# A change to a kernel

A Trainium2 kernel in raw Bass. Each change is traced through the code before it is run; then its result is given, and at the end why.

## The inputs

From the reference program:

~~~python
kernel_name = 'mk_gnn_resnorm_d4_gnn_r8_47b7a5'
~~~

The reference program's inputs, by name, type and shape:

~~~text
x: float32 [12500, 64]
src: int32 [412500]
dst: int32 [412500]
edge_attr_32: float32 [412500, 32]
edge_type_64: int32 [412500]
edge_weight1: float32 [412500, 1]
L0_gnn_basis: float32 [64, 64, 64]
L0_gnn_comp: float32 [64, 64]
L0_gnn_bias: float32 [64]
L0_gnn_res_w: float32 [64, 64]
L0_gnn_res_b: float32 [64]
L0_gnn_gamma: float32 [64]
L0_gnn_beta: float32 [64]
L1_gnn_W1: float32 [64, 128]
L1_gnn_b1: float32 [128]
L1_gnn_W2: float32 [128, 64]
L1_gnn_b2: float32 [64]
L2_gnn_mW1: float32 [160, 128]
L2_gnn_mb1: float32 [128]
L2_gnn_mW2: float32 [128, 64]
L2_gnn_mb2: float32 [64]
L2_gnn_uW1: float32 [128, 128]
L2_gnn_ub1: float32 [128]
L2_gnn_uW2: float32 [128, 64]
L2_gnn_ub2: float32 [64]
~~~

## The kernel

This version passes the check below. Parts that the changes do not touch are left out, as marked.

~~~python
import numpy as np
import concourse.bass as bass
from concourse import mybir
from contextlib import ExitStack
F32 = mybir.dt.float32
I32 = mybir.dt.int32
BF16 = mybir.dt.bfloat16
ALU = mybir.AluOpType
ACT = mybir.ActivationFunctionType
AX = mybir.AxisListType
N = 12500
E = 412500
P = 128
NT = 98
NP = NT * P
LAST = N - (NT - 1) * P
K = 24
KB = 26
EB = K * P
NB = 135
NR = 64
NQ = K // 4
ACCW = NP + P
NPAD = NB * EB - E
KL = -(-E // P) - (NB - 1) * K
# ... lines 26 to 49 stand in the diff
        def sb(name, shape, dt=F32):
            return ctx.enter_context(nc.sbuf_tensor(name, shape, dt))
        def dram(name, shape, dt=F32):
            return nc.dram_tensor(name, shape, dt).ap()
        Yd = dram("Yd", (NP, NR * 64))
        Td = dram("Td", (NP, 64))
        Ud = dram("Ud", (NP, 64))
# ... lines 57 to 63 stand in the diff
        basei = sb("basei", [P, NB + 1], I32)
        basea = sb("basea", [P, NA + 1], I32)
        basef = sb("basef", [P, NA + 1])
        X = sb("X", [P, NT * 64])
        Z = sb("Z", [P, NT * 65])
        deg = sb("deg", [P, NT])
        flagi = sb("flagi", [1, 1], I32)
        pcol = sb("pcol", [P, 1])
        halfi = sb("halfi", [1, 2 * NB + 4], I32)
        slot = sb("slot", [P, NA])
# ... lines 74 to 76 left out
        acc = sb("acc", [P, ACCW])
        vb = sb("vb", [P, 10 * 128])
        wA = sb("wA", [P, 256])
        wB = sb("wB", [P, 512])
        wC = sb("wC", [P, 512])
        big = sb("big", [P, 4 * KB * P])
        G = [big[:, j * KB * P:(j + 1) * KB * P] for j in range(2)]
        OH = [big[:, (j + 2) * KB * P:(j + 3) * KB * P] for j in range(2)]
        mt = [sb(f"mt{j}", [P, MA], I32) for j in range(2)]
        ix = [sb(f"ix{j}", [P, KA], I32) for j in range(2)]
        rel = [sb(f"rel{j}", [P, K]) for j in range(2)]
        PT_ = ctx.enter_context(nc.psum_tensor("ps", [P, 4096], F32))
        PS = [PT_[:, 512 * i:512 * (i + 1)] for i in range(8)]
# ... lines 90 to 93 left out
        def bc_f(v, t=NT, f=64):
            return v.unsqueeze(2).to_broadcast([P, t, f])
        def bc_t(v, t, f):
            return v.unsqueeze(1).to_broadcast([P, t, f])
        stored = ctx.enter_context(nc.semaphore("stored"))
        DENSE = {}
        def phase(names, body):
# ... lines 101 to 107 left out
            DENSE.update({n: ctx.enter_context(nc.semaphore(n)) for n in names if n not in DENSE})
            with ExitStack() as s:
                body(DENSE, s.enter_context(nc.Block()), s)
        used = []
        GENERAL = ["sa", "sb", "st", "sv", "su", "sn", "sz", "sl", "sq", "sr", "sx", "sw", "sk"]
        def edge_phase(names, body, *swdge):
# ... lines 114 to 126 stand in the diff
                turn(2 * i + 1, 1, i)
                turn(2 * i + 2, 0, i + 1)
            turn(count - 2, 1, count // 2 - 1)
            turn(count - 1, 0, count // 2)
        def at(b, n):
            return type(b) is int and b == n
        def reg(e, v):
            return v if type(v) is int else e.snap(v)
        def chain(eng, sem):
            n = [0]
            def link(ins):
                n[0] += 1
                ins.then_inc(sem, 1)
                eng.wait_ge(sem, n[0])
# ... lines 141 to 144 left out
        def ytab(sm, block, s):
            def loc(name, shape, dt=F32):
                return s.enter_context(nc.sbuf_tensor(name, shape, dt))
# ... lines 148 to 155 left out
            R3 = [R[q][:, :].rearrange("p (r o) -> p r o", o=64) for q in range(3)]
            da, di = acc[:, 0:NCA], acc[:, NCA:2 * NCA].bitcast(I32)
            lo_, hi_ = acc[:, NCA:2 * NCA], acc[:, 2 * NCA:3 * NCA]
            d0i, df = acc[:, 2 * NCA:3 * NCA + 1].bitcast(I32), Z[:, 0:NCA + 1]
# ... lines 160 to 167 stand in the diff
                return PS[c][:, :].rearrange("p (o r) -> p r o", r=64)
            def store(e, t):
                for h in range(2):
# ... lines 171 to 175 left out
            def _(e):
                def load(g):
                    t0, n = GRP[g]
                    if g >= 2:
                        e.wait_ge(sm["sp"], 7 * (g - 1))
                    for h in (LO, HI):
                        e.dma_start(xt[g % 2][h, 0:n * P], xT[:, t0 * P:(t0 + n) * P]).then_inc(sm[f"x{g % 2}"], 16)
                for q in range(4):
                    e.dma_start(big[0:64, 2048 * q:2048 * (q + 1)], basis[:, 2048 * q:2048 * (q + 1)]).then_inc(sm[f"wq{q}"], 16)
                load(0)
# ... lines 186 to 192 stand in the diff
                e.sem_inc(sm["go"], 1)
                e.dma_start(di, dstp).then_inc(sm["d"], 16)
                e.dma_start(d0i, d0.to_broadcast([P, NCA + 1])).then_inc(sm["d"], 16)
# ... lines 196 to 202 left out
            def _(e):
                link = chain(e, sm["sp"])
                flags = chain(e, sm["fl"])
                outside = (lambda: nc.gpsimd.tensor_copy(da, di),
# ... lines 207 to 211 left out
                           lambda: nc.gpsimd.tensor_tensor(da, da, da, ALU.mult),
                           lambda: nc.gpsimd.tensor_scalar(da, da, (W / 2) ** 2, None, ALU.is_gt),
                           lambda: nc.gpsimd.tensor_scalar(lo_, lo_, -0.5, None, ALU.is_lt),
# ... lines 215 to 220 stand in the diff
                    e.wait_ge(sm[f"x{g % 2}"], 32 * (g // 2 + 1))
                    if g >= 2:
                        e.wait_ge(sm["m"], 8 * (GRP[g - 2][0] + 4))
# ... lines 224 to 227 left out
                    link(nc.gpsimd.tensor_tensor(xr[HI, a], v[HI, a], xh[HI, a], ALU.subtract))
                    link(nc.gpsimd.tensor_copy(xA[g % 2][HI, a], xr[HI, a]))
                    link(nc.gpsimd.tensor_tensor(xr[HI, a], xr[HI, a], xA[g % 2][HI, a], ALU.subtract))
# ... lines 231 to 240 stand in the diff
                for o in range(64):
                    if o % 16 == 0:
                        e.wait_ge(sm[f"wq{o // 16}"], 16)
# ... lines 244 to 262 left out
            def evac(e, par, sem, copy, tiles):
                e.wait_ge(sm["ws"], 9)
                for t in tiles:
                    for c in range(par, 8, 2):
# ... lines 267 to 270 left out
                        copy(st[u % 4][:, (c % 4) * 512:(c % 4) * 512 + 512], PS[c][:, :]).then_inc(sm[sem], 1)
            @block.vector
            def _(e):
                nc.vector.memset(ones[:, :], 1.0)
                for c in range(9):
                    if c < 8:
                        e.wait_ge(sm["w0"], c + 1)
                        nc.vector.tensor_tensor(Wt[c], wps(c), R3[0][:, :, 8 * c:8 * c + 8],
                                                ALU.subtract).then_inc(sm["w1"], 1)
                    if c:
                        o = slice(8 * c - 8, 8 * c)
                        e.wait_ge(sm["w2"], c)
                        nc.vector.tensor_tensor(Wt[c - 1][LO], Wt[c - 1][LO], R3[1][LO, :, o],
                                                ALU.subtract).then_inc(sm["w3"], 1)
                nc.vector.tensor_copy(R[2][HI, :], R[0][HI, :]).then_inc(sm["ws"], 1)
                evac(e, 0, "cv", nc.vector.tensor_copy, range(8))
# ... lines 287 to 300 stand in the diff
                nc.vector.tensor_scalar(flagi[:, :], PS[0][0:1, 0:1], float(NPA), None, ALU.subtract)
            @block.scalar
            def _(e):
                e.dma_start(cT, compT).then_inc(sm["wc"], 16)
# ... lines 305 to 310 left out
                for c in range(10):
                    if c < 8:
                        e.wait_ge(sm["we"], c + 1)
                        nc.scalar.activation(R3[0][:, :, 8 * c:8 * c + 8], wps(c), ACT.Copy).then_inc(sm["w0"], 1)
                    if 1 <= c < 9:
                        e.wait_ge(sm["w1"], c)
                        nc.scalar.activation(R3[1][:, :, 8 * c - 8:8 * c], Wt[c - 1], ACT.Copy).then_inc(sm["w2"], 1)
                    if c >= 2:
                        e.wait_ge(sm["w3"], c - 1)
                        nc.scalar.activation(R3[2][LO, :, 8 * c - 16:8 * c - 8], Wt[c - 2][LO], ACT.Copy).then_inc(sm["ws"], 1)
                evac(e, 1, "ca", lambda d, sr: nc.scalar.activation(d, sr, ACT.Copy), range(NT))
                e.wait_ge(sm["v"], 16 * len(loads))
        phase(["wq0", "wq1", "wq2", "wq3", "wc", "we", "l", "go", "v", "sl", "w0", "w1", "w2", "w3", "ws", "x0", "x1", "sp", "d", "fl", "fc", "fm", "m", "cv", "ca", "y0", "y1", "y2", "y3"], ytab)
        def typed_pass(sm, block, s):
# ... lines 325 to 351 stand in the diff
            def sync(e):
                def load(b, j):
# ... lines 354 to 375 stand in the diff
                        e.wait_ge(sm["pe"], reg(e, b))
# ... lines 377 to 398 stand in the diff
                    e.wait_ge(sm[f"m{j}"], loaded)
                    nc.vector.scalar_tensor_tensor(out=ix[j][:, :], in0=mt[j][:, 0:KA], scalar=float(NR),
                                                   in1=mt[j][:, KA:2 * KA], op0=ALU.mult, op1=ALU.add).then_inc(sm["ix"], 1)
# ... lines 402 to 406 left out
                    nc.vector.tensor_tensor(rl[j][:, :], mt[j][:, 2 * KA:3 * KA], mt[j][:, 3 * KA:3 * KA + 1].to_broadcast([P, KA]),
                                            ALU.subtract).then_inc(sm["pr"], 1)
                    e.wait_ge(sm["pr"], n)
                    nc.vector.scalar_tensor_tensor(out=two(vw[j][:, :]), in0=two(vw[j][:, :]), scalar=float(NT),
# ... lines 411 to 417 stand in the diff
                                            bc_f(vw[j][:, KA:2 * KA][:, k], m, NT), ALU.is_equal)
                    nc.vector.tensor_tensor(olo[r][:, 0:m, :], bc_t(iof[:, 0:P], m, P),
                                            bc_f(cl[j][:, KA:2 * KA][:, k], m, P), ALU.is_equal).then_inc(sm[f"gb{g}"], 1)
                def add(b, j):
                    at = e.value_load(basea[0:1, bass.ds(b, 1)], min_val=0, max_val=N)
                    dst = acc[0:65, bass.ds(at, P)]
# ... lines 424 to 526 stand in the diff
                            if c < PC_N:
                                nc.scalar.activation(wz[:, PC[c], 0:64], z3[:, PC[c], :], ACT.Copy).then_inc(sm["s1"], 1)
                            if c:
                                e.wait_ge(sm["s2"], c)
# ... lines 531 to 543 stand in the diff
                            if c >= 2:
                                e.wait_ge(sm["s5"], c - 1)
                            nc.vector.tensor_tensor(rest[c % 2], z3[:, PC[c], :], wz[:, PC[c], 0:64],
                                                    ALU.subtract).then_inc(sm["s2"], 1)
                        if c:
# ... lines 549 to 609 stand in the diff
        def choose(sm, block, fast, slow):
            engines = {"sync": block.sync, "gpsimd": block.gpsimd, "vector": block.vector,
                       "tensor": block.tensor, "scalar": block.scalar}
# ... lines 613 to 622 left out
        def general(sm, table, typed, wide, stores=0):
            F = P if wide else 65 if typed else 64
# ... lines 625 to 632 left out
            def chunks(e, f):
# ... lines 634 to 700 left out
            def vector(e):
                ready = chain(e, sm["sz"])
# ... lines 703 to 710 left out
                    def link(ins):
                        n[0] += 1
                        ins.then_inc(sm["sr"], 1)
                        e.wait_ge(sm["sr"], c * L + n[0])
# ... lines 715 to 744 left out
                def g(t):
                    e.wait_ge(sm["st"], t + (NB * K + 1))
                    dst = acc[0:F, bass.ds(t * P, P)]
# ... lines 748 to 750 left out
        PT = 14
        NPC = NT // PT
        PC = [slice(p * PT, (p + 1) * PT) for p in range(NPC)]
        def ln_vector(e, link, sm, src, d, sq, pre=None):
# ... lines 755 to 774 left out
        def dense0(sm, block, s):
            xt = OH[0][:, 0:1536].rearrange("p (a n) -> p a n", a=3)
            tr = OH[0][0:64, 1536:3072].rearrange("p (a n) -> p a n", a=3)
# ... lines 778 to 787 left out
            def at(p):
                return -(-PT * (p + 1) // 4) - 1
# ... lines 790 to 1100 left out
        def wide(sm, block, s):
# ... lines 1102 to 1117 left out
            def sync(e):
# ... lines 1119 to 1123 left out
                def load(b, j):
                    e.dma_start(dr[:, :], dstr[b].to_broadcast([HR, K * P])).then_inc(sm["dq"], 16)
                    e.dma_start(te[j][HR:P, :], efT[b].rearrange("f c n -> f (c n)")).then_inc(sm[f"f{j}"], 16)
                def turn(b, j, i):
                    if type(b) is not int or b + 2 < NB:
                        e.wait_ge(sm[f"g{j}"], 16 * K * i + 16 * K)
                        e.wait_ge(sm["rel"], reg(e, b + 1))
                        indices(b + 2, j)
                        e.wait_ge(sm["x2"], reg(e, b + 2))
                        load(b + 2, j)
# ... lines 1134 to 1143 left out
            def gpsimd(e):
                def turn(b, j, i):
                    if not at(b, 0):
                        e.wait_ge(sm["x2"], reg(e, b))
                    e.wait_ge(sm[f"m{j}"], 16 * i + 16)
                    e.sem_inc(sm["pool"], 1)
                    last, n = at(b, NB - 1), reg(e, b + 1)
                    for k in range(KL if last else K):
                        if k == 14:
                            e.wait_ge(sm["p0"], n)
                            e.sem_inc(sm["pool"], 1)
                        e.indirect_dma_start(gv[j][:, k, :], None, Pd,
                                             bass.IndirectOffsetOnAxis(ap=mt[j][:, k:k + 1], axis=0)
                                             ).then_inc(sm[f"g{j}"], 16)
                short_blocks(e, turn, NB)
            def vector(e):
                e.sem_inc(sm["x2"], 1)
                nc.vector.tensor_copy(ioP, io[:, :]).then_inc(sm["io"], 1)
# ... lines 1162 to 1191 left out
                def add(b, n):
                    at = e.value_load(basei[0:1, bass.ds(b, 1)], min_val=0, max_val=N)
                    e.wait_ge(sm["tr"], n)
                    dst = acc[:, bass.ds(at, P)]
                    nc.vector.tensor_tensor(dst, dst, turned, ALU.add).then_inc(sm["acc"], 1)
                def turn(b, j, i):
                    first, last, b = at(b, 0), at(b, NB - 1), reg(e, b)
                    n = reg(e, b + 1)
                    if not last:
                        prep(1 - j, 16 * (i + 1 + j), reg(e, b + 2), 16 * b + 32)
                    e.wait_ge(sm[f"g{j}"], 16 * K * i + 16 * (KL if last else K))
                    gather(0, j, n)
                    if last:
                        middle(0, n)
                        add_parts(b)
                        add(b - 1, b)
                        low(0, n)
                        return
                    gather(1, j, n)
                    middle(0, n)
                    gather(2, j, n)
                    if not first:
                        add_parts(b)
                    middle(1, n)
                    if not first:
                        add(b - 1, b)
                    low(0, n)
                    middle(2, n)
                    low(1, n)
                    low(2, n)
                    targets(1 - j)
# ... lines 1223 to 1228 left out
            def scalar(e):
                def load(b, j):
                    for h in range(2):
                        at = e.value_load(halfi[0:1, bass.ds(2 * b + h, 1)], min_val=0, max_val=N)
                        e.dma_start(qw[j][h][0:HR, :], Qd[bass.ds(at, HR), :]).then_inc(sm[f"f{j}"], 16)
# ... lines 1234 to 1239 left out
                def turn(b, j, i):
                    n = reg(e, b + 1)
                    high(0, n)
                    if at(b, NB - 1):
                        middle(0, n)
                        return
                    high(1, n)
                    middle(0, n)
                    high(2, reg(e, b + 2))
                    middle(1, n)
                    middle(2, n)
                    if type(b) is not int or b + 2 < NB:
                        load(b + 2, j)
# ... lines 1253 to 1255 left out
            def tensor(e):
# ... lines 1257 to 1272 left out
                    nc.tensor.transpose(turned, total[:, :], idt[:, :]).then_inc(sm["tr"], 1)
                def turn(b, j, i):
                    first, last, b = at(b, 0), at(b, NB - 1), reg(e, b)
                    nxt = 1 if at(b, NB - 2) else 0 if last else ST
                    n = reg(e, b + 1)
                    if not first:
                        turned_sum(b)
                    for q in range(1 if last else ST):
                        e.wait_ge(sm[f"o{q}"], n)
                        agg(j, q, KL if last else K)
                        if q == 0 and nxt:
                            e.wait_ge(sm[f"f{1 - j}"], 48 * (i + j) + 48)
                        if q < nxt:
                            pre(1 - j, q)
# ... lines 1287 to 1295 left out
        def dense2(sm, block, s):
# ... lines 1297 to 1305 left out
            def at(p):
                return -(-PT * (p + 1) // 4) + 2
# ... lines 1308 to 1316 left out
            def _(e):
                e.wait_ge(sm["w"], 64)
                def first(g):
# ... lines 1320 to 1326 left out
                def second(g):
# ... lines 1328 to 1366 left out
            def _(e):
                link = chain(e, sm["d"])
                def one(g):
# ... lines 1370 to 1374 left out
                    nc.vector.tensor_tensor(c[:, 0:n, 64:128], c[:, 0:n, 64:128], r, ALU.add).then_inc(sm["c1"], 1)
# ... lines 1376 to 1404 left out
                for p in range(NPC):
                    nc.vector.tensor_tensor(x3[:, PC[p], :], z3[:, PC[p], :], bc_f(st2[:, PC[p]], PT),
                                            ALU.mult).then_inc(sm["tv"], 1)
            @block.scalar
            def _(e):
                e.wait_ge(sm["w"], 64)
                def two(g):
# ... lines 1412 to 1415 left out
                    nc.scalar.activation(cT[g % 2][:, 0:n * P], PS[2 + g % 2][:, 0:n * P], ACT.Copy).then_inc(sm["c2"], 1)
# ... lines 1417 to 1423 left out
                for g in range(NG + 5):
# ... lines 1425 to 1428 left out
                    for p in range(NPC):
                        if g == at(p) + 2:
                            ln_scalar(e, sm, z3, sq3, p)
# ... lines 1432 to 1444 stand in the diff
            f"{n}{q}" for n in ("p", "x", "hi", "y", "c", "o") for q in range(3)], wide, "g0", "g1", "si")
        phase(["w", "o", "p1", "p2", "p3", "p4", "c1", "c2", "c3", "c4", "cp", "d", "v", "r", "ld", "lq",
               "sv", "tv"], dense2)
# ... lines 1448 to 1451 left out
def kernel(**inputs):
# ... lines 1453 to 1455 left out
    src, dst, typ = (_blocks(g[n], f) for n, f in (("src", np.arange(NPAD + 2 * EB) * 97 % N), ("dst", FAR),
# ... lines 1457 to 1463 left out
    base = np.zeros((1, NB + 1), np.int32)
    base[0, :NB] = g["dst"][::EB]
    base[0, NB] = N
    basa = np.full((1, NA + 1), N, np.int32)
    basa[0, :NA] = g["dst"][::KA * P]
    d0 = np.full((max((NB + 2) * K, (NA + 2) * KA) + 1,), N, np.int32)
# ... lines 1470 to 1472 left out
    arrays = {
        "x": xp.reshape(NT, P, 64).transpose(1, 0, 2).reshape(P, NT * 64),
        "xT": xp.T,
        "meta": np.concatenate([src, typ, dst, np.broadcast_to(d0b[:, None, :], (NB + 2, P, K + 1))], axis=2),
        "metaA": np.concatenate([srcA, typA, dstA, np.broadcast_to(d0a[:, None, :], (NA + 2, P, KA + 1)),
                                 _blocks(g["edge_weight1"], 0, NA, KA).view(np.int32)], axis=2),
# ... lines 1479 to 1486 stand in the diff
        "base": base,
        "basa": basa,
        "ident": np.eye(P, dtype=np.float32),
        "iota": np.tile(np.arange(P, dtype=np.float32), (P, 1)),
# ... lines 1491 to 1518 left out
~~~

## The check

Each version is built for the chip and then run in the instruction-level simulator with its race detector on. The run must end, and the outputs must be finite and agree with the reference within bounds. A version can fail by a data race, a semaphore race, a deadlock, NaN or inf, wrong values, a read of memory that it has not written, or a refusal by the build. The simulator fills memory that was never written with NaN and refuses most reads of bytes that still belong to an earlier tile.

## Change 1, to the kernel above

~~~diff
--- before.py
+++ after.py
@@ -26,24 +26,24 @@
 FAR = 1 << 20
 NCH = NB * K
 MW = 4 * K + 1
-KA = 25
+KA = 30
 NA = -(-E // (P * KA))
 LA = -(-E // P) - (NA - 1) * KA
 NPA = NA * KA * P - E
 NCA = NA * KA
 MA = 5 * KA + 1
 W = 5
-D = KA * W
+D = P
 HD = NT // 2 * D
-GN = 4
-GC = KA // GN
-GM = KA - (GN - 1) * GC
-TR = -(-KA // 3)
-RS = GM * ((W + 1) * NT + P)
+GC = 6
+GN = KA // GC
+TR = KA // 3
+TH = TR // 2
+RS = GC * ((W + 1) * NT + P)
 PC_N = 7
 GRP = [(g * 4, min(4, NT - g * 4)) for g in range((NT + 3) // 4)]
 EPS = 1e-5
-def build(nc, x, xT, meta, metaA, dstp, d0, d0s, jrow, half, dstr, wgt, efT, base, basa, ident, iota, basis, compT, l0v, res_wT,
+def build(nc, x, xT, meta, metaA, dstp, d0, half, dstr, wgt, efT, base, basa, ident, iota, basis, compT, l0v, res_wT,
           W1, l1b1, W2, l1b2, mW1, mb1, mW2, mb2, uW1, ub1, uW2, ub2, out):
     ctx = ExitStack()
     with ctx:
@@ -57,7 +57,7 @@
         Pd = dram("Pd", (NP, P))
         Qd = dram("Qd", (NP + P, P))
         Ad = dram("Ad", (NP + P, P))
-        Aj = [dram(f"Aj{j}", (NA // 2 + 1, P, 2 * HD), BF16) for j in range(2)]
+        Aj = [dram(f"Aj{j}", (NA // 2, P, 2 * HD), BF16) for j in range(2)]
         idt = sb("idt", [P, P])
         io = sb("io", [P, P])
         ones = sb("ones", [P, P])
@@ -114,13 +114,22 @@
             own = {n: ctx.enter_context(nc.semaphore(f"p{len(used)}_{n}")) for n in ("sg", "sh", "sc") + swdge}
             used.append(own)
             phase(GENERAL + names, lambda sm, block, s: body(sm | own, block, s))
-        def blocks(e, turn, count, between=None):
+        def pairs(e, turn, count, between=None):
             turn(0, 0, 0)
             if between:
                 between()
-            with e.Fori(0, count // 2, 1) as i:
-                turn(2 * i + 1, 1, i)
+            turn(1, 1, 0)
+            with e.Fori(0, count // 2 - 1, 1) as i:
                 turn(2 * i + 2, 0, i + 1)
+                turn(2 * i + 3, 1, i + 1)
+        def short_pairs(e, turn, count):
+            turn(0, 0, 0)
+            turn(1, 1, 0)
+            with e.Fori(0, count // 2 - 2, 1) as i:
+                turn(2 * i + 2, 0, i + 1)
+                turn(2 * i + 3, 1, i + 1)
+            turn(count - 2, 0, count // 2 - 1)
+            turn(count - 1, 1, count // 2 - 1)
         def short_blocks(e, turn, count):
             turn(0, 0, 0)
             with e.Fori(0, count // 2 - 1, 1) as i:
@@ -160,8 +169,8 @@
             cnt = st1[:, 0:1]
             bas = big[0:64, 0:8192].rearrange("b (o i) -> b o i", i=P)
             cT = wA[0:64, 0:64]
-            sl, sj = wB[0:D, 0:2 * NA].bitcast(I32), wB[0:D, 2 * NA:2 * NA + 1]
-            sa, sb_ = wC[0:D, 0:NA], wC[0:D, NA:2 * NA]
+            width = wC[:, 0:NA]
+            first_of = acc[:, 3 * NCA + 1:3 * NCA + 1 + NA]
             H = 2048
             LO, HI = slice(0, 64), slice(64, P)
             def wps(c):
@@ -186,7 +195,7 @@
                 load(1)
                 loads = [(pcol[:, :], iota[0:1, :].rearrange("a b -> b a")), (basea[:, :], basa.to_broadcast([P, NA + 1])),
                          (basei[:, :], base.to_broadcast([P, NB + 1])),
-                         (sl, d0s), (sj, jrow), (io[:, :], iota), (idt[:, :], ident), (halfi[:, :], half), (X[:, :], x)]
+                         (io[:, :], iota), (idt[:, :], ident), (halfi[:, :], half), (X[:, :], x)]
                 for d, sr in loads:
                     e.dma_start(d, sr).then_inc(sm["l"], 16)
                 e.wait_ge(sm["l"], 16 * len(loads))
@@ -215,6 +224,12 @@
                            lambda: nc.gpsimd.tensor_scalar(hi_, hi_, -0.5, None, ALU.is_lt),
                            lambda: nc.gpsimd.tensor_tensor(da, da, lo_, ALU.add),
                            lambda: nc.gpsimd.tensor_tensor(da, da, hi_, ALU.add),
+                           lambda: nc.gpsimd.tensor_copy(first_of, basea[:, 0:NA]),
+                           lambda: nc.gpsimd.tensor_tensor(lo_.rearrange("p (b k) -> p b k", k=KA),
+                                                           df[:, 0:NCA].rearrange("p (b k) -> p b k", k=KA),
+                                                           bc_f(first_of, NA, KA), ALU.subtract),
+                           lambda: nc.gpsimd.tensor_scalar(lo_, lo_, P - W + 0.5, None, ALU.is_gt),
+                           lambda: nc.gpsimd.tensor_tensor(da, da, lo_, ALU.add),
                            lambda: nc.gpsimd.tensor_scalar(da, da, 0.5, None, ALU.is_gt))
                 for g, (t0, n) in enumerate(GRP):
                     a = slice(0, n * P)
@@ -231,10 +246,12 @@
                     link(nc.gpsimd.tensor_copy(xB[g % 2][HI, a], xr[HI, a]))
                     if g == 4:
                         e.wait_ge(sm["d"], 32)
-                    if 4 <= g < 17:
+                        e.wait_ge(sm["go"], 1)
+                    if 4 <= g < 4 + len(outside):
                         flags(outside[g - 4]())
                 e.wait_ge(sm["fc"], 1)
                 nc.gpsimd.memset(acc[:, :], 0.0)
+                nc.gpsimd.memset(Z[:, :], 0.0)
             @block.tensor
             def _(e):
                 e.wait_ge(sm["wc"], 16)
@@ -287,14 +304,10 @@
                 e.wait_ge(sm["go"], 1)
                 link = chain(e, sm["sl"])
                 link(nc.vector.tensor_copy(basef[:, :], basea[:, :]))
-                nc.vector.scalar_tensor_tensor(out=sa, in0=sl[:, 0:NA], scalar=sj, in1=basef[0:D, 0:NA], op0=ALU.add,
-                                               op1=ALU.subtract)
-                link(nc.vector.tensor_tensor(sb_, sl[:, NA:2 * NA], sl[:, 0:NA], ALU.subtract))
-                link(nc.vector.tensor_scalar(sb_, sb_, sj, None, ALU.is_gt))
-                link(nc.vector.scalar_tensor_tensor(out=sa, in0=sa, scalar=1.0, in1=sb_, op0=ALU.add, op1=ALU.mult))
-                nc.vector.tensor_scalar(slot[0:D, :], sa, 1.0, None, ALU.subtract)
+                link(nc.vector.tensor_tensor(width, basef[:, 1:NA + 1], basef[:, 0:NA], ALU.subtract))
+                nc.vector.tensor_scalar(slot[:, :], width, pcol[:, :], None, ALU.is_gt)
                 evac(e, 0, "cv", nc.vector.tensor_copy, range(8, NT - 8))
-                e.wait_ge(sm["fl"], 13)
+                e.wait_ge(sm["fl"], 17)
                 nc.vector.tensor_reduce(cnt, da, AX.X, ALU.add).then_inc(sm["fc"], 1)
                 evac(e, 0, "cv", nc.vector.tensor_copy, range(NT - 8, NT))
                 e.wait_ge(sm["fm"], 1)
@@ -325,27 +338,27 @@
             table = Yd.rearrange("n (r o) -> (n r) o", o=64)
             def loc(name, shape, dt=F32):
                 return s.enter_context(nc.sbuf_tensor(name, shape, dt))
-            gv = [big[:, KA * 65 * j:KA * 65 * (j + 1)].rearrange("p (k f) -> p k f", f=65) for j in range(2)]
-            o0, o1 = KA * 130, KA * 130 + KA * P
+            gv = [v.rearrange("p (k f) -> p k f", f=65) for v in (big[:, 0:KA * 65], loc("gv1", [P, KA * 65])[:, :])]
+            o0, o1 = KA * 65, KA * 65 + KA * P
             oh = big[:, o0:o1].rearrange("p (k n) -> p k n", n=P)
             aj = [Z[:, 0:HD].bitcast(BF16), big[:, o1:o1 + HD].bitcast(BF16)]
-            aw = [a.rearrange("p (c k d) -> p c k d", c=NT, k=KA) for a in aj]
+            aw = [a.rearrange("p (c d) -> p c d", d=D) for a in aj]
+            pl = [loc(f"pl{j}", [1, KA], I32)[:, :] for j in range(2)]
             ring = [loc(f"ring{j}", [P, RS], BF16) for j in range(2)]
-            one = [ring[j][:, 0:GM * W * NT].rearrange("p (k v) -> p k v", v=W * NT) for j in range(2)]
-            oex = [ring[j][:, GM * W * NT:GM * (W + 1) * NT].rearrange("p (k v) -> p k v", v=NT) for j in range(2)]
-            olo = [ring[j][:, GM * (W + 1) * NT:RS].rearrange("p (k v) -> p k v", v=P) for j in range(2)]
+            one = [ring[j][:, 0:GC * W * NT].rearrange("p (k v) -> p k v", v=W * NT) for j in range(2)]
+            oex = [ring[j][:, GC * W * NT:GC * (W + 1) * NT].rearrange("p (k v) -> p k v", v=NT) for j in range(2)]
+            olo = [ring[j][:, GC * (W + 1) * NT:RS].rearrange("p (k v) -> p k v", v=P) for j in range(2)]
             rl = [loc(f"rl{j}", [P, KA]) for j in range(2)]
             cl = [loc(f"cl{j}", [P, 2 * KA], I32) for j in range(2)]
             vw = [loc(f"vw{j}", [P, 2 * KA]) for j in range(2)]
             TL = -(-LA // 3)
-            chunks = [slice(GC * g, GC * (g + 1) if g < GN - 1 else KA) for g in range(GN)]
+            chunks = [slice(GC * g, GC * (g + 1)) for g in range(GN)]
             def copied(b, t):
-                return 3 * b + t // 3 + 1
+                return TH * b + t // 2 + 1
             ag = [PS[0][0:65, P * j:P * (j + 1)] for j in range(2)]
             pw = [PS[0][:, 2 * P + KA * j:2 * P + KA * (j + 1)] for j in range(2)]
             iof = PS[1][:, 0:W * NT]
-            trip = [PT_[:, 1024 + 1536 * q:2560 + 1536 * q].rearrange("p (s x) -> p s x", s=3)[:, :, 0:W * NT].rearrange(
-                "p s (d c) -> p c s d", c=NT) for q in range(2)]
+            bank = [PS[2 + q][:, 0:W * NT].rearrange("p (d c) -> p c d", c=NT) for q in range(6)]
             wgt_ = [mt[j][:, MA - KA:MA].bitcast(F32) for j in range(2)]
             def two(v):
                 return v.rearrange("p (s k) -> p s k", k=KA)
@@ -354,22 +367,23 @@
                     e.dma_start(mt[j][:, :], metaA[b]).then_inc(sm[f"m{j}"], 16)
                 def store(b, j, i):
                     if at(b, NA - 1):
-                        e.wait_ge(sm[f"av{(TL - 1) % 3}"], copied(b, TL - 1))
+                        e.wait_ge(sm[f"av{(TL - 1) % 2}"], copied(b, TL - 1))
                     else:
-                        e.wait_ge(sm[f"av{(TR - 1) % 3}"], reg(e, copied(b, TR - 1)))
+                        e.wait_ge(sm[f"av{(TR - 1) % 2}"], reg(e, copied(b, TR - 1)))
                     e.dma_start(Aj[j][i], aj[j]).then_inc(sm[f"o{j}"], 16)
                 def turn(b, j, i):
                     if type(b) is not int or b + 2 < NA:
                         b = reg(e, b)
                         e.wait_ge(sm["pw"], reg(e, b + 1))
+                        e.wait_ge(sm["pl"], reg(e, b + 1))
                         load(b + 2, j)
                     store(b, j, i)
                 load(0, 0)
                 load(1, 1)
-                short_blocks(e, turn, NA)
+                short_pairs(e, turn, NA)
                 for j in range(2):
-                    e.wait_ge(sm[f"m{j}"], 16 * (NA // 2 + 1 - j))
-                    e.wait_ge(sm[f"o{j}"], 16 * (NA // 2 + 2 - j))
+                    e.wait_ge(sm[f"m{j}"], 16 * (NA // 2))
+                    e.wait_ge(sm[f"o{j}"], 16 * (NA // 2 + 1))
             def gpsimd(e):
                 def turn(b, j, i):
                     if not at(b, 0):
@@ -377,22 +391,22 @@
                     e.wait_ge(sm["ix"], reg(e, b + 1))
                     e.sem_inc(sm["pool"], 1)
                     first, last = at(b, 0), at(b, NA - 1)
-                    done = reg(e, 3 * b)
+                    done = reg(e, TH * b)
                     for k in range(LA if last else KA):
-                        if k == 19 and not first:
-                            e.wait_ge(sm["cm1"], done)
+                        if k == 23 and not first:
+                            e.wait_ge(sm["cm0"], done)
                             e.sem_inc(sm["pool"], 1)
                         e.indirect_dma_start(
                             gv[j][:, k, 0:64], None, table,
                             bass.IndirectOffsetOnAxis(ap=ix[j][:, k:k + 1], axis=0)).then_inc(sm[f"g{j}"], 16)
-                short_blocks(e, turn, NA)
+                short_pairs(e, turn, NA)
             def vector(e):
                 for h in range(4):
                     n = min(P, W * NT - P * h)
                     nc.vector.tensor_scalar(iof[:, P * h:P * h + n], io[:, 0:n], float(P * h), None,
                                             ALU.add).then_inc(sm["io"], 1)
-                nc.vector.memset(oex[1][:, GM - 1, :], 0.0).then_inc(sm["io"], 1)
-                nc.vector.memset(olo[1][:, GM - 1, :], 0.0).then_inc(sm["io"], 1)
+                nc.vector.memset(oex[1][:, GC - 1, :], 0.0).then_inc(sm["io"], 1)
+                nc.vector.memset(olo[1][:, GC - 1, :], 0.0).then_inc(sm["io"], 1)
                 for j in range(2):
                     nc.vector.memset(gv[j][:, :, 64:65], 1.0).then_inc(sm["io"], 1)
                 def prep(b, j, loaded, n):
@@ -411,7 +425,7 @@
                                                    in1=bc_t(cl[j][:, 0:KA], 2, KA), op0=ALU.mult,
                                                    op1=ALU.add).then_inc(sm["vw"], 1)
                 def group(j, g, n):
-                    r, k = g % 2, chunks[g]
+                    r, k = (j + g) % 2, chunks[g]
                     m = k.stop - k.start
                     nc.vector.tensor_tensor(one[r][:, 0:m, :], bc_t(iof, m, W * NT), bc_f(vw[j][:, k], m, W * NT), ALU.is_equal)
                     nc.vector.tensor_tensor(oex[r][:, 0:m, :], bc_t(iof[:, 0:NT], m, NT),
@@ -424,103 +438,118 @@
                     nc.vector.tensor_tensor(dst, dst, ag[j], ALU.add).then_inc(sm["acc"], 1)
                 def weight(j):
                     nc.vector.tensor_copy(pw[j], wgt_[j]).then_inc(sm["pw"], 1)
+                def places(j):
+                    nc.vector.tensor_tensor(pl[j], mt[j][0:1, 3 * KA:4 * KA], mt[j][0:1, 3 * KA:3 * KA + 1].to_broadcast([1, KA]),
+                                            ALU.subtract).then_inc(sm["pl"], 1)
                 def turn(b, j, i):
                     first, last, b = at(b, 0), at(b, NA - 1), reg(e, b)
-                    n, c0, c1, c2 = reg(e, b + 1), reg(e, 3 * b), reg(e, 3 * b + 1), reg(e, 3 * b + 2)
+                    n, seen = reg(e, b + 1), [reg(e, TH * b + g) for g in range(GN)]
                     kn = LA if last else KA
-                    if not first:
-                        e.wait_ge(sm["cm0"], c0)
+                    def columns(g):
+                        if GC * g < kn:
+                            if g or not first:
+                                e.wait_ge(sm["cm0"], seen[g])
+                            group(j, g, n)
                     e.wait_ge(sm["vw"], n)
-                    group(j, 0, n)
+                    columns(0)
                     if not first:
                         e.wait_ge(sm["mul"], b)
                     if not last:
                         prep(b + 1, 1 - j, 16 * (i + 1 + j), reg(e, b + 2))
-                    e.wait_ge(sm["cm0"], c1)
-                    group(j, 1, n)
+                    columns(1)
                     e.wait_ge(sm["pe"], n)
                     nc.vector.tensor_tensor(oh[:, 0:kn, :], bc_t(iof[:, 0:P], kn, P), bc_f(rl[j][:, 0:kn], kn, P), ALU.is_equal)
-                    e.wait_ge(sm["cm2"], c1)
-                    group(j, 2, n)
+                    columns(2)
                     if not first:
                         add(b - 1, 1 - j)
                     if not last:
                         weight(1 - j)
-                    e.wait_ge(sm["cm1"], c2)
-                    group(j, 3, n)
+                        if not first:
+                            e.wait_ge(sm["av0"], seen[0])
+                        places(1 - j)
+                    columns(3)
+                    columns(4)
+                    if first:
+                        nc.vector.memset(big[:, o1:o1 + HD], 0.0).then_inc(sm["zj"], 1)
                     e.wait_ge(sm[f"g{j}"], 16 * KA * i + 16 * kn)
                     nc.vector.tensor_tensor(gv[j][:, 0:kn, 0:64], gv[j][:, 0:kn, 0:64], bc_f(pw[j][:, 0:kn], kn, 64),
                                             ALU.mult).then_inc(sm["mul"], 1)
                 e.wait_ge(sm["io"], 8)
                 prep(0, 0, 16, 1)
                 weight(0)
-                short_blocks(e, turn, NA)
+                places(0)
+                short_pairs(e, turn, NA)
                 e.wait_ge(sm["pe"], NA + 1)
-                add(NA - 1, 0)
+                add(NA - 1, 1)
             def tensor(e):
                 e.sem_inc(sm["pe"], 1)
                 def turn(b, j, i):
                     first, last, b = at(b, 0), at(b, NA - 1), reg(e, b)
-                    n, done = reg(e, b + 1), [reg(e, 3 * b + h) for h in range(4)]
+                    n, done = reg(e, b + 1), [reg(e, TH * b + h) for h in range(TH)]
                     for k in range(LA if last else KA):
-                        g, t = min(k // GC, GN - 1), k // 3
-                        c = k - GC * g
-                        r = g % 2
-                        q = 2 + 3 * ((j + t) % 2) + k % 3
+                        g, c, t = k // GC, k % GC, k // 3
+                        r = (j + g) % 2
+                        q = 2 + 3 * (t % 2) + k % 3
                         if c == 0:
                             e.wait_ge(sm[f"gb{g}"], n)
-                        if k % 3 == 0:
-                            if t >= 2 or not first:
-                                e.wait_ge(sm[f"av{(t - 2) % 3}"], done[(t - 2) // 3 + 1])
+                        if k % 3 == 0 and (t >= 2 or not first):
+                            e.wait_ge(sm[f"av{t % 2}"], done[t // 2])
                         nc.tensor.matmul(PS[q][:, 0:W * NT], olo[r][:, c, :], one[r][:, c, :], start=True, stop=False)
-                        pr, pc = (r, c - 1) if c else (1 - r, GC - 1 if g else GM - 1)
+                        pr, pc = (r, c - 1) if c else (1 - r, GC - 1)
                         mm = nc.tensor.matmul(PS[q][:, 0:NT], olo[pr][:, pc, :], oex[pr][:, pc, :], start=False, stop=True)
                         if k % 3 == 2 or k == (LA if last else KA) - 1:
-                            mm.then_inc(sm[f"cm{t % 3}"], 1)
+                            mm.then_inc(sm[f"cm{t % 2}"], 1)
                     e.wait_ge(sm["mul"], n)
                     kn = LA if last else KA
                     for k in range(kn):
                         mm = nc.tensor.matmul(ag[j], gv[j][:, k, :], oh[:, k, :], start=(k == 0), stop=(k == kn - 1))
                     mm.then_inc(sm["pe"], 1)
-                short_blocks(e, turn, NA)
+                short_pairs(e, turn, NA)
             def scalar(e):
                 e.sem_inc(sm["o0"], 16)
                 e.sem_inc(sm["o1"], 16)
                 def turn(b, j, i):
-                    done = [reg(e, 3 * b + h) for h in (1, 2, 3)]
+                    kn, b = LA if at(b, NA - 1) else KA, b if type(b) is int else reg(e, b)
+                    done = [reg(e, TH * b + h + 1) for h in range(TH)]
+                    if at(b, 1):
+                        e.wait_ge(sm["zj"], 1)
                     e.wait_ge(sm[f"o{j}"], 16 * i + 16)
-                    for t in range(TL if at(b, NA - 1) else TR):
-                        e.wait_ge(sm[f"cm{t % 3}"], done[t // 3])
-                        m = min(3, KA - 3 * t)
-                        nc.scalar.activation(aw[j][:, :, 3 * t:3 * t + m, :], trip[(j + t) % 2][:, :, 0:m, :],
-                                             ACT.Copy).then_inc(sm[f"av{t % 3}"], 1)
-                short_blocks(e, turn, NA)
+                    e.sem_inc(sm["ro"], 1)
+                    e.wait_ge(sm["pl"], reg(e, b + 1))
+                    e.sem_inc(sm["rp"], 1)
+                    for k in range(kn):
+                        t = k // 3
+                        if k % GC == 0:
+                            v = nc.values_load_multi_w_load_instructions(
+                                pl[j][0:1, k:k + GC], engines=[mybir.EngineType.Activation], min_val=0, max_val=P - W,
+                                skip_runtime_bounds_check_because="the flag sends blocks with other places to the general path")[1]
+                        if k % 3 == 0:
+                            e.wait_ge(sm[f"cm{t % 2}"], done[t // 2])
+                        copy = nc.scalar.activation(aw[j][:, :, bass.ds(v[k % GC], W)], bank[3 * (t % 2) + k % 3], ACT.Copy)
+                        if k % 3 == 2 or k == kn - 1:
+                            copy.then_inc(sm[f"av{t % 2}"], 1)
+                short_pairs(e, turn, NA)
             choose(sm, block, {"sync": sync, "gpsimd": gpsimd, "vector": vector, "tensor": tensor, "scalar": scalar},
                    general(sm, table, True, False))
         def conv(table, tag, stores):
             def body(sm, block, s):
                 wz = big[:, 0:NT * 96].bitcast(BF16).rearrange("p (t f) -> p t f", f=192)
-                HB = HD + P - D
-                b0 = NT * 96 + HB // 2
+                b0 = NT * 96 + HD // 2
                 buf = [big[:, NT * 96:b0].bitcast(BF16),
-                       s.enter_context(nc.sbuf_tensor(f"cb{tag}0", [P, HB], BF16))[:, :],
-                       s.enter_context(nc.sbuf_tensor(f"cb{tag}1", [P, HB], BF16))[:, :],
-                       Z[:, 0:HB // 2].bitcast(BF16)]
+                       s.enter_context(nc.sbuf_tensor(f"cb{tag}0", [P, HD], BF16))[:, :],
+                       s.enter_context(nc.sbuf_tensor(f"cb{tag}1", [P, HD], BF16))[:, :],
+                       Z[:, 0:HD // 2].bitcast(BF16)]
                 rest = [s.enter_context(nc.sbuf_tensor(f"cr{tag}{j}", [P, PT * 64], F32))[:, :].rearrange("p (t f) -> p t f", f=64)
                         for j in range(2)]
-                tt = [s.enter_context(nc.sbuf_tensor(f"ct{tag}{j}", [P, 64], F32)) for j in range(2)]
-                tp = [s.enter_context(nc.sbuf_tensor(f"cp{tag}{j}", [P, 192], BF16)) for j in range(2)]
-                sel = [s.enter_context(nc.sbuf_tensor(f"cs{tag}{j}", [P, D], BF16)) for j in range(2)]
+                tt = [s.enter_context(nc.sbuf_tensor(f"ct{tag}{j}", [P, 64], F32))[:, :] for j in range(2)]
                 pa = [PS[j][:, 0:192] for j in range(2)]
-                pt = [PS[2 + j][0:64, 0:D] for j in range(2)]
+                pt = [PS[2 + j][0:64, 0:P] for j in range(2)]
                 def load(e, h, b, j, i):
                     u = 2 * j + h
-                    if type(b) is int:
-                        e.wait_ge(sm["zf"], 3)
                     e.wait_ge(sm["fr"], 2 * b + (h + 1))
                     e.dma_start(buf[u][:, 0:HD], Aj[j][i][:, HD * h:HD * (h + 1)]).then_inc(sm[f"w{u}"], 16)
                 def sync(e):
-                    blocks(e, lambda b, j, i: load(e, 0, b, j, i), NA)
+                    pairs(e, lambda b, j, i: load(e, 0, b, j, i), NA)
                 def scalar(e):
                     def split():
                         for c in range(PC_N + 1):
@@ -531,13 +560,11 @@
                                 nc.scalar.activation(wz[:, PC[c - 1], 64:128], rest[(c - 1) % 2], ACT.Copy).then_inc(sm["s3"], 1)
                         e.wait_ge(sm["s1"], PC_N)
                         e.wait_ge(stored, stores)
-                        e.wait_ge(sm["zf"], 4)
-                    blocks(e, lambda b, j, i: load(e, 1, b, j, i), NA, split)
+                        e.wait_ge(sm["s2"], PC_N)
+                    pairs(e, lambda b, j, i: load(e, 1, b, j, i), NA, split)
                 def vector(e):
-                    e.sem_inc(sm["ce"], 16)
+                    e.sem_inc(sm["ce"], 2)
                     e.sem_inc(sm["ct"], 2)
-                    for u in range(3):
-                        nc.vector.memset(buf[u][:, HD:HB], 0.0).then_inc(sm["zf"], 1)
                     for c in range(PC_N + 1):
                         if c < PC_N:
                             e.wait_ge(sm["s1"], c + 1)
@@ -549,61 +576,46 @@
                             e.wait_ge(sm["s3"], c)
                             nc.vector.tensor_tensor(wz[:, PC[c - 1], 128:192], rest[(c - 1) % 2], wz[:, PC[c - 1], 64:128],
                                                     ALU.subtract).then_inc(sm["s5"], 1)
-                    e.wait_ge(sm["s2"], PC_N)
-                    e.wait_ge(stored, stores)
-                    nc.vector.memset(buf[3][:, HD:HB], 0.0).then_inc(sm["zf"], 1)
                     def add(b, j):
                         at = e.value_load(basea[0:1, bass.ds(b, 1)], min_val=0, max_val=N)
                         e.wait_ge(sm["tr"], b + 3)
                         e.wait_ge(sm["ct"], b + 2)
-                        dst = acc[0:64, bass.ds(at, D)]
+                        dst = acc[0:64, bass.ds(at, P)]
                         nc.vector.tensor_tensor(dst, dst, pt[j], ALU.add).then_inc(sm["ct"], 1)
                     def turn(b, j, i):
                         if type(b) is not int or b:
                             add(b - 1, 1 - j)
-                        t, p = tt[j][0:D, :], tp[j][0:D, :]
                         e.wait_ge(sm["tr"], b + 1)
-                        nc.vector.tensor_scalar(sel[j][0:D, :], io[0:D, 0:D], slot[0:D, bass.ds(b, 1)], None,
-                                                ALU.is_equal).then_inc(sm["ce"], 1)
                         e.wait_ge(sm["fr"], 2 * b + 6)
-                        nc.vector.tensor_copy(t, pa[j][0:D, 0:64]).then_inc(sm["ce"], 1)
-                        for q in (1, 2):
-                            e.wait_ge(sm["ce"], 8 * b + (17 + q))
-                            nc.vector.tensor_tensor(t, t, pa[j][0:D, 64 * q:64 * q + 64], ALU.add).then_inc(sm["ce"], 1)
-                        for q in (0, 1):
-                            e.wait_ge(sm["ce"], 8 * b + (20 + 2 * q))
-                            nc.vector.tensor_copy(p[:, 64 * q:64 * q + 64], t).then_inc(sm["ce"], 1)
-                            e.wait_ge(sm["ce"], 8 * b + (21 + 2 * q))
-                            nc.vector.tensor_tensor(p[:, 128:192] if q else t, t, p[:, 64 * q:64 * q + 64],
-                                                    ALU.subtract).then_inc(sm["ce"], 1)
-                    blocks(e, turn, NA)
-                    add(NA - 1, 0)
+                        nc.vector.tensor_reduce(tt[j], pa[j].rearrange("p (s f) -> p f s", s=3), AX.X,
+                                                ALU.add).then_inc(sm["cr"], 1)
+                        e.wait_ge(sm["cr"], b + 1)
+                        nc.vector.tensor_scalar(tt[j], tt[j], slot[:, bass.ds(b, 1)], None, ALU.mult).then_inc(sm["ce"], 1)
+                    pairs(e, turn, NA)
+                    add(NA - 1, 1)
                 def tensor(e):
                     e.sem_inc(sm["tr"], 2)
                     e.sem_inc(sm["fr"], 4)
-                    e.wait_ge(sm["zf"], 3)
                     def place(b, j):
-                        e.wait_ge(sm["ce"], 8 * b + 24)
+                        e.wait_ge(sm["ce"], b + 3)
                         e.wait_ge(sm["ct"], b + 1)
-                        for q in range(3):
-                            last = nc.tensor.matmul(pt[j], tp[j][0:D, 64 * q:64 * q + 64], sel[j][0:D, :],
-                                                    start=(q == 0), stop=(q == 2))
-                        last.then_inc(sm["tr"], 1)
+                        e.sem_inc(sm["rt"], 1)
+                        nc.tensor.transpose(pt[j], tt[j], idt[:, :]).then_inc(sm["tr"], 1)
                     def turn(b, j, i):
-                        e.wait_ge(sm["ce"], 8 * b + 4)
+                        e.wait_ge(sm["ce"], b + 1)
                         for h in range(2):
                             e.wait_ge(sm[f"w{2 * j + h}"], 16 * i + 16)
                             for c in range(NT // 2):
                                 t = NT // 2 * h + c
                                 if type(b) is int and t % PT == 0:
                                     e.wait_ge(sm["s5"], t // PT + 1)
-                                last = nc.tensor.matmul(pa[j], buf[2 * j + h][:, D * c:D * c + P], wz[:, t, :],
+                                last = nc.tensor.matmul(pa[j], buf[2 * j + h][:, D * c:D * c + D], wz[:, t, :],
                                                         start=(t == 0), stop=(t == NT - 1))
                             last.then_inc(sm["fr"], 1)
                             if h == 0 and (type(b) is not int or b):
                                 place(b - 1, 1 - j)
-                    blocks(e, turn, NA, lambda: e.wait_ge(sm["zf"], 4))
-                    place(NA - 1, 0)
+                    pairs(e, turn, NA)
+                    place(NA - 1, 1)
                 choose(sm, block, {"sync": sync, "vector": vector, "tensor": tensor, "scalar": scalar},
                        general(sm, table, False, False, stores))
             return body
@@ -1432,13 +1444,13 @@
                 e.wait_ge(sm["sv"], 1)
                 roots(e, sm, 1, st2[:, :])
                 roots(e, sm, 2, st2[:, :])
-        edge_phase(["m0", "m1", "o0", "o1", "ix", "pool", "mul", "pe", "io", "pw", "pr", "vw", "acc"] + [
-            f"{n}{t}" for n, c in (("cm", 3), ("av", 3), ("gb", 4)) for t in range(c)], typed_pass, "g0", "g1")
+        edge_phase(["m0", "m1", "o0", "o1", "ix", "pool", "mul", "pe", "io", "pw", "pr", "vw", "acc", "pl", "zj", "ro", "rp"] + [
+            f"{n}{t}" for n, c in (("cm", 2), ("av", 2), ("gb", GN)) for t in range(c)], typed_pass, "g0", "g1")
         phase(["w", "x0", "x1", "x2", "one", "cv", "pe", "rl", "y", "bd", "bq", "ss", "sc", "at2", "zx", "d", "v", "r", "ld", "lq",
                "dg", "tv", "o", "at", "ac"], dense0)
-        edge_phase(["w0", "w1", "w2", "w3", "fr", "s1", "s2", "s3", "s5", "zf", "ce", "ct", "tr"], conv(Td, 0, 16 * NPC))
+        edge_phase(["w0", "w1", "w2", "w3", "fr", "s1", "s2", "s3", "s5", "cr", "rt", "ce", "ct", "tr"], conv(Td, 0, 16 * NPC))
         phase(["w", "zw", "o", "p", "q", "t", "h", "z", "c", "a"], dense1)
-        edge_phase(["w0", "w1", "w2", "w3", "fr", "s1", "s2", "s3", "s5", "zf", "ce", "ct", "tr"], conv(Ud, 1, 16 * (NPC + 13)))
+        edge_phase(["w0", "w1", "w2", "w3", "fr", "s1", "s2", "s3", "s5", "cr", "rt", "ce", "ct", "tr"], conv(Ud, 1, 16 * (NPC + 13)))
         phase(["w", "zq", "oz", "ep", "eq", "o0", "o1", "o2", "pe", "ev", "xt", "xc", "pp", "d", "v", "r", "ld", "lq",
                "xb", "tv"], dense1b)
         edge_phase(["m0", "m1", "f0", "f1", "dq", "w", "io", "ot", "oh", "rel", "pool", "ag", "tr", "sm", "acc"] + [
@@ -1479,8 +1491,6 @@
         "d0": d0[None, :NCA + 1],
         "half": d0[None, :(NB + 2) * K:K // 2],
         "dstr": dst.transpose(0, 2, 1).reshape(NB + 2, 1, EB),
-        "d0s": np.concatenate([np.repeat(d0[o:o + NCA].reshape(NA, KA), W, axis=1).T for o in range(2)], axis=1),
-        "jrow": np.tile(np.arange(W, dtype=np.float32), KA)[:, None],
         "dstp": dstA[:NA].transpose(1, 0, 2).reshape(P, NCA),
         "wgt": _blocks(g["edge_weight1"], 0),
         "efT": ef.reshape(NB + 2, K, P, 32).transpose(0, 3, 1, 2),
~~~

### Trace

1. Hunks in order.
 - Constants: KA 30, D 128, GC 6, GN 5, TR 10, TH 5, RS. `build` loses d0s and jrow.
 - `Aj` has NA // 2 entries per parity.
 - `pairs` and `short_pairs` replace `blocks`.
 - ytab: `width` in wC, `first_of` in acc, four more flag operations, a Pool memset of Z, and a new `slot`.
 - typed_pass: gv1 and pl0/pl1 buffers, rings by (j+g)%2, six single banks, semaphores pl, zj, ro, rp, cm0-1, av0-1, gb0-4.
 - Scalar copies go to runtime columns of aj.
 - conv: tensor_reduce, mask and transpose replace the placement matmuls; cr and rt replace zf.
 - The semaphore lists and the arrays follow.

2. Sizes. E/P rounds up to 3223 chunks. NA = ceil(412500/3840) = 108, which is even. LA = 3223-3210 = 13, TL = 5, NCA = 3240, HD = 6272, RS = 4296. In `big`, gv0 takes 0:1950, oh 1950:5790, and aj[1] 5790:12062, below 13312. Z has 6370 columns against 6272. In conv, buf[0] ends at 9408+3136 = 12544. `first_of` is acc 9721:9829, inside 12672 and just past d0i's end at 9721. Typed-pass growth is gv1 7800 B plus small tiles, less 2864 B of ring. The printed tiles sum to about 198 KB (decimal) against about 208 KiB, so the few unprinted small tiles fit. Conv's local tiles shrink.

3. Loop drivers. `short_pairs` runs 0, 1, then i = 0..51 giving 2..105, then 106 and 107 with i = 53. `pairs` runs 0, 1, then 53 trips giving 2..107. Final waits in sync: m{j} has 54 loads, matching 16*54. o{j} has its seed of 16 plus 54 stores, matching 16*55. Index 53 fits Aj's 54 entries. The counts agree.

4. Flag chain. The list grows from 13 to 17, and `4 <= g < 4 + len(outside)` ends at 20, below 25 groups. Vector waits fl >= 17. Does `first_of` read basea too early? `e.wait_ge(sm["go"], 1)` follows the l wait on sync. lo_ is reused only after it was added into da, and each operation is linked. df in Z survives, since hi_ is in acc. Z's memset follows fc, which follows all flags. Whether an unprinted ytab tile lies in Z is in left-out lines.

5. Ring reuse. Group g of block b writes ring (j+g)%2 after cm0 >= 5b+g. cm0 counts even triples, so this value means triple 2(g-1) is done, whose first chunk was the last reader of group g-2's final slot. For g = 0 and b >= 1, 5b means the previous block's triple 8 (chunks 24-26). That covers its group 4's first chunk, and the ring's occupant was its group 3. Block 1, g = 0: ring 1, cm0 >= 5, group 3 free. The previous block's last group lies in ring 1-j, where `pr = 1-r` looks. Block 0 reads ring 1's slot 5, which the memsets zero; columns(1) overwrites it only after cm0 >= 1. Closed.

6. PSUM banks. Even triples use 2-4, odd ones 5-7. PE at triple t waits av{t%2} >= 5b+t//2, the previous triple of the same parity. At t = 0 of block 1, av0 >= 5 means triple 8 copied. The scalar waits cm{t%2} >= 5b+t//2+1. Last block: k = 12 is triple 4, cm0 = 535+3 = 538, and sync waits av0 >= copied(107,4) = 538. columns(3) and (4) are skipped there, and PE asks only gb0-2. These agree. Bank 0: weight and add follow pe >= b+1, and PE's next aggregate follows mul, so Vector and PE are apart.

7. pl. `places(1-j)` overwrites what the scalar read in block b-1. It waits av0 >= 5b, a copy of chunk 26, after the load of values 24..29 at k = 24. The scalar waits pl >= b+1: one from the first call plus one per turn. Sync reloads mt[j] only after pl >= b+1 and pw >= b+1. The operands are int32 of small value on one partition, exact. Nothing the scalar must do for block b-1 needs Vector to pass this wait, so no cycle forms.

8. Written bytes of aj. Copies touch only columns v..v+4; do other columns hold NaN or garbage? aj[0] is Z, memset in ytab before the block ends. aj[1] is memset under zj, which the scalar awaits at b = 1. Later blocks leave stale but finite columns past the last place. `slot` is width > p, so rows at or beyond base[b+1]-base[b] are multiplied by 0. The straddling node base[b+1] is dropped in block b and added in b+1 through oex. Middle chunks overwrite the next node's column in order with the combined value. The last width is N-base, which keeps all nodes. Gaps would need a jump beyond W, and the printed flags cover the distance.

9. Range of v. A block holds about 116 nodes and chunk 29 starts near 113, so 123 is rarely exceeded. If it is, the new flag term sends the run to the general path. Unused entries of block 107 are N-base, about 50. ds(v,5) ends at or below 128.

10. Overlapping copies on the scalar engine: v[k+1] may be v[k]+4, so two activations write one column with no semaphore. Is that a race? It is write after write only, and the Trainium skill's PSUM page states ScalarE's queue is strict FIFO. Nothing on that engine reads aj. Sync reads after the last triple's av increment. The order holds, though whether the detector credits it is the residual risk.

11. Stores. The scalar's next write of aj[j] at index i waits o{j} >= 16i+16, the seed plus i stores. Closed.

12. conv. load waits fr >= 2b+h+1, exactly the value when block b-2's half is consumed. Vector reduces after fr >= 2b+6 and tr >= b+1, so tt[j] was transposed for b-2. cr then orders reduce and mask. place waits ce >= b+3 (seed 2 plus b+1 masks) and ct >= b+1, so pt[j] was added for b-2. add waits tr >= b+3 and ct >= b+2. PE's turn waits ce >= b+1. Block 0: 1 <= 2, passes. Last: place(107) needs ce 110 = 2+108. Banks 0-1 and 2-3 alternate. One PSUM input per Vector operation, and the fp32 transpose [128,64] to [64,128] is legal. acc ends at 12500+128 = 12628, below 12672.

13. Z as buf[3]: scalar loads it after s1 and s2 >= 7 and `stored`, so all readers of z3 are finished. This replaces zf >= 4.

14. Pool: gv[j] is guarded by pe as before. The k == 23 wait, cm0 >= 5b, needs only block b-1. The last block has 13 gathers, and Vector waits 16*13 over the total. Host padding for NA and KA is in left-out lines.

15. Forecast: no printed line yields a fault. The riskiest access is the runtime-placed overlapping copy into aj, closed by the scalar engine's FIFO order, the o{j} wait and the zj and Z memsets. Remaining doubt lies in unprinted ytab tiles and the build's handling of many register loads.

Verdict before the run: it passes the check (chance of passing: 76 in 100).

### Result

The version failed with a data race.

~~~text
RaceCondition: Single-core race (core 0)
WRITE(Z) without proper synchronization with prior op WRITE(Z) which is Activation instruction #427, but this WRITE is only synchronized with Activation instructions through #426.
Prior Instruction I-8500 : ACT Activation out=[dt.bfloat16@Z_set:R[Activation_tmp_8498][[12740, 128], [128, 98], [1, 5]]] in=[dt.float32@ps_set+1024:[[4096, 128], [1, 98], [98, 5]], 0, 1, 0] func=ActivationFunctionType.Copy 
Current Instruction I-8505 : ACT Activation out=[dt.bfloat16@Z_set:R[Activation_tmp_8503][[12740, 128], [128, 98], [1, 5]]] in=[dt.float32@ps_set+1536:[[4096, 128], [1, 98], [98, 5]], 0, 1, 0] func=ActivationFunctionType.Copy 
~~~

## Trying a fix

Step 10 named this risk. I-8500 and I-8505 are neighbouring copies into Z, from banks 2 and 3 (ps_set+1024, +1536), five columns each at runtime places. No wait separates #427 from the next write; queue order alone is refused. Each copy must wait for its predecessor.

~~~diff
--- before.py
+++ after.py
@@ -526,7 +526,13 @@
                         if k % 3 == 0:
                             e.wait_ge(sm[f"cm{t % 2}"], done[t // 2])
+                        if k % 3:
+                            e.wait_ge(sm["s1"], 2 * TR * b + (2 * t + k % 3))
+                        elif k:
+                            e.wait_ge(sm[f"av{(t - 1) % 2}"], done[(t - 1) // 2])
                         copy = nc.scalar.activation(aw[j][:, :, bass.ds(v[k % GC], W)], bank[3 * (t % 2) + k % 3], ACT.Copy)
                         if k % 3 == 2 or k == kn - 1:
                             copy.then_inc(sm[f"av{t % 2}"], 1)
+                        else:
+                            copy.then_inc(sm["s1"], 1)
                 short_pairs(e, turn, NA)
             choose(sm, block, {"sync": sync, "gpsimd": gpsimd, "vector": vector, "tensor": tensor, "scalar": scalar},
@@ -1445,5 +1451,5 @@
                 roots(e, sm, 1, st2[:, :])
                 roots(e, sm, 2, st2[:, :])
-        edge_phase(["m0", "m1", "o0", "o1", "ix", "pool", "mul", "pe", "io", "pw", "pr", "vw", "acc", "pl", "zj", "ro", "rp"] + [
+        edge_phase(["m0", "m1", "o0", "o1", "ix", "pool", "mul", "pe", "io", "pw", "pr", "vw", "acc", "pl", "zj", "ro", "rp", "s1"] + [
             f"{n}{t}" for n, c in (("cm", 2), ("av", 2), ("gb", GN)) for t in range(c)], typed_pass, "g0", "g1")
         phase(["w", "x0", "x1", "x2", "one", "cv", "pe", "rl", "y", "bd", "bq", "ss", "sc", "at2", "zx", "d", "v", "r", "ld", "lq",
~~~

Within a triple, s1 counts two unfinished-triple copies per triple, twenty per full block; across triples the previous av count is awaited. Every copy is thus ordered after its predecessor, and between blocks o0 or o1 holds the buffer. Block 107 ends with chunk 12 incrementing av0, so all older counts stay. The name s1 already serves conv, likely reset between phases. The risks are that reset, the build's register demand and a later hidden fault. Chance of passing: 74 in 100.

The patched version passed the check.

The run confirms that both waits order neighbouring copies and that `s1` may be shared with conv, whose reset between phases was a guess at left-out lines. The patch cures the race, though it was not run on a chip. It gives up overlap between neighbouring copies even where their windows are disjoint. "Every copy is thus ordered after its predecessor" fails at `k` 0, which waits on `o{j}`; its predecessor wrote the other buffer.

## Why change 1 failed

The message reports it: a write to Z follows an earlier write to Z by the same engine, and no semaphore wait covers the completion of the earlier one. It names the registers that place the two windows and not their values; five-column windows overlap wherever the next place is less than five columns further on. Before the change each copy wrote `3 * t:3 * t + m`, so the slices of one block were disjoint, and `o{j}` separated the blocks that share a buffer. Runtime places took that protection away.

Chip harm is unclear. The Trainium skill's ScalarE page says back-to-back ACTIVATEs overlap by about 93 ns, and its PSUM page calls the queue strict FIFO, which is not a statement that overlapping writes land in order.

The trace in hindsight. Step 10 went wrong. It found the exact kind of pair, asked whether it was a race, and closed it with "ScalarE's queue is strict FIFO". That treats queue order as completion order, and it set aside write after write because nothing on the engine reads aj. It left "whether the detector credits it" open, and the forecast was still a pass.

The printed code held the warning: `chain` increments and waits after each instruction on one engine, and `add` in conv waits `ct >= b + 2` before it rewrites acc.

Step 8's "in order with the combined value" and step 15's closure lean on the same assumption. Step 10's other claim, that sync's `av` wait on the last copy covers the earlier ones, is not what the message reports: `group`, in the kernel that passed before the change, likewise signals three writes with one increment on the last. The recounted sizes and semaphore totals in steps 2, 3, 5, 6 and 12 hold, and the patched version keeps those counts.

To carry over. When a change turns disjoint static output slices into runtime windows that may overlap, check that between any two ScalarE writes, or two VectorE writes, that may overlap there is a wait, direct or through another engine, that covers the completion of the first, or an explicit drain; a strict FIFO queue does not satisfy this checker.
